# A change to a kernel

A Trainium2 kernel in raw Bass for eight cores. Each change is traced through the code before it is run; then its result is given, and at the end why.

## The inputs

From the reference program:

~~~python
kernel_name = 'mk_prb_d1_jaxref_1024_aeea22'
def setup_inputs(seed: int = 0):
    np.random.seed(seed)
    _w = jnp.asarray
    def _L0_attn_setup():
        import jax, jax.numpy as jnp
        import numpy as np
        NUM_HEADS = 16
        ENCODER_DIM = 1024
        HEAD_DIM = ENCODER_DIM // NUM_HEADS
        BATCH, SEQ_LEN = (2, 2048)
        def alibi_slopes(num_heads):
            x = (2.0 ** 8) ** (1.0 / num_heads)
            return jnp.asarray([1.0 / x ** (i + 1) for i in range(num_heads)], dtype=jnp.float32)
        key = jax.random.key(seed)
        ks = jax.random.split(key, 9)
        d = ENCODER_DIM
        s = 0.02
        return {'inputs': jax.random.normal(ks[0], (BATCH, SEQ_LEN, d), dtype=jnp.float32), 'Wq': jax.random.normal(ks[1], (d, d), dtype=jnp.float32) * s, 'bq': jax.random.normal(ks[2], (d,), dtype=jnp.float32) * s, 'Wk': jax.random.normal(ks[3], (d, d), dtype=jnp.float32) * s, 'bk': jax.random.normal(ks[4], (d,), dtype=jnp.float32) * s, 'Wv': jax.random.normal(ks[5], (d, d), dtype=jnp.float32) * s, 'bv': jax.random.normal(ks[6], (d,), dtype=jnp.float32) * s, 'Wo': jax.random.normal(ks[7], (d, d), dtype=jnp.float32) * s, 'bo': jax.random.normal(ks[8], (d,), dtype=jnp.float32) * s}
    _L0_attn_in = _L0_attn_setup()
    def _L0_ffn_setup():
        import jax, jax.numpy as jnp
        import numpy as np
        D_IN, D_HID = (1024, 4096)
        def _ternary(key, shape):
            return jax.random.randint(key, shape, -1, 2).astype(jnp.float32)
        def _tlin(x, w, s):
            return jnp.einsum('bsi,oi->bso', x, w) * s
        key = jax.random.key(seed)
        ks = jax.random.split(key, 12)
        inv = lambda fan: 1.0 / np.sqrt(fan).astype(np.float32)
        return {'x': jax.random.normal(ks[0], (4, 2048, D_IN), dtype=jnp.float32), 'w1_w': _ternary(ks[1], (D_HID, D_IN)), 'w1_s': jax.random.uniform(ks[2], (D_HID,), dtype=jnp.float32) * inv(D_IN), 'w2_w': _ternary(ks[3], (D_HID, D_IN)), 'w2_s': jax.random.uniform(ks[4], (D_HID,), dtype=jnp.float32) * inv(D_IN), 'h1_w': _ternary(ks[5], (D_HID, D_HID)), 'h1_s': jax.random.uniform(ks[6], (D_HID,), dtype=jnp.float32) * inv(D_HID), 'h2_w': _ternary(ks[7], (D_HID, D_HID)), 'h2_s': jax.random.uniform(ks[8], (D_HID,), dtype=jnp.float32) * inv(D_HID), 'w3_w': _ternary(ks[9], (D_IN, D_HID)), 'w3_s': jax.random.uniform(ks[10], (D_IN,), dtype=jnp.float32) * inv(D_HID)}
    _L0_ffn_in = _L0_ffn_setup()
    _d = {
        "L0_attn_inputs": _L0_attn_in["inputs"],
        "L0_attn_Wq": _L0_attn_in["Wq"],
        "L0_attn_bq": _L0_attn_in["bq"],
        "L0_attn_Wk": _L0_attn_in["Wk"],
        "L0_attn_bk": _L0_attn_in["bk"],
        "L0_attn_Wv": _L0_attn_in["Wv"],
        "L0_attn_bv": _L0_attn_in["bv"],
        "L0_attn_Wo": _L0_attn_in["Wo"],
        "L0_attn_bo": _L0_attn_in["bo"],
        "L0_ffn_w1_w": _L0_ffn_in["w1_w"],
        "L0_ffn_w1_s": _L0_ffn_in["w1_s"],
        "L0_ffn_w2_w": _L0_ffn_in["w2_w"],
        "L0_ffn_w2_s": _L0_ffn_in["w2_s"],
        "L0_ffn_h1_w": _L0_ffn_in["h1_w"],
        "L0_ffn_h1_s": _L0_ffn_in["h1_s"],
        "L0_ffn_h2_w": _L0_ffn_in["h2_w"],
        "L0_ffn_h2_s": _L0_ffn_in["h2_s"],
        "L0_ffn_w3_w": _L0_ffn_in["w3_w"],
        "L0_ffn_w3_s": _L0_ffn_in["w3_s"],
    }
    _x0 = _d["L0_attn_inputs"]
    _d["L0_attn_inputs"] = jax.random.normal(jax.random.fold_in(jax.random.key(seed), 1), (4, 4096, 1024), dtype=_x0.dtype)
    del _x0
    return _d
~~~

## The kernel

This version passes the check below. Parts that the changes do not touch are left out, as marked.

~~~python
import math
from contextlib import ExitStack
import numpy as np
import concourse.bass as bass
import concourse.mybir as mybir
from concourse.bass_utils import run_bass_kernel_spmd
F32 = mybir.dt.float32
BF16 = mybir.dt.bfloat16
AF = mybir.ActivationFunctionType
ALU = mybir.AluOpType
B, S, E, H, D = 4, 4096, 1024, 16, 64
DH, QC, NKT = 4096, 2048, 32
THRESH = 64.0
EPS = 1e-5
_xb = (2.0 ** 8) ** (1.0 / H)
SLOPES32 = [float(np.float32(1.0 / _xb ** (i + 1))) for i in range(H)]
def _kt0(h):
    lo = 3968.0 - THRESH / SLOPES32[h]
    return 0 if lo <= 0 else min(NKT - 1, int(math.ceil(lo / 128.0)))
KT0 = [_kt0(h) for h in range(H)]
NP = H // 2
PK0 = [min(KT0[2 * P], KT0[2 * P + 1]) for P in range(NP)]
P0 = [min(P for P in range(NP) if PK0[P] <= kt) for kt in range(NKT)]
KOFF = [sum(NKT - PK0[p] for p in range(P)) * 128 for P in range(NP)]
NPT = sum(NKT - k for k in PK0)
VOFF = [sum(NP - P0[k] for k in range(kt)) * 130 for kt in range(NKT)]
PAIR_ORDER = [7, 0, 6, 1, 5, 2, 4, 3]
BASE = 16512
XN_AT, XIN_AT, V_AT, K_AT, Q_AT, TAB_AT = 0, 65536, 81888, 116224, 150016, 182784
DYN_AT = TAB_AT + 3840
TOK = [(0, 342), (1024, 1366), (684, 1708)]
HN = [342, 342, 340]
A_SZ = 16 * 342 * 2
RAW_AT, T_AT, G_AT, X_AT = 76608, 92992, 125824, 169600
SLOT_OF = [i % 7 if i < 14 else (i - 14) % 3 for i in range(NKT)]
SLOT_NEXT = [next((j for j in range(i + 1, NKT) if SLOT_OF[j] == SLOT_OF[i]), None) for i in range(NKT)]
SLOT_USE = [sum(SLOT_OF[j] == SLOT_OF[i] for j in range(i + 1)) for i in range(NKT)]
def v_units(kt, hf):
    pa = max(P0[kt], 4 * hf)
    return [("V", kt, pa, 4 * hf + 4)] if pa < 4 * hf + 4 else []
def k_units(c, hf):
    return [("K", P, c, 0) for P in range(4 * hf + 3, 4 * hf - 1, -1) if PK0[P] < 4 * c + 4]
def tile_units(kt):
    u = v_units(kt, 1) + v_units(kt, 0)
    return u + k_units(kt // 4, 1) + k_units(kt // 4, 0) if kt % 4 == 0 else u
AFTER = [[] for _ in range(NKT)]
# ... lines 47 to 50 left out
for _i in range(6, NKT):
    AFTER[_i] = tile_units(33 - _i)
AFTER[31] = AFTER[31] + tile_units(1) + tile_units(0)
UNITS = [u for a in AFTER for u in a]
UNIT0 = [sum(len(a) for a in AFTER[:i]) for i in range(NKT)]
NU = len(UNITS)
V_DONE = {kt: max(n for n, u in enumerate(UNITS) if u[0] == "V" and u[1] == kt) + 1 for kt in range(NKT)}
BATCHES = [[(qc, P, k) for k in range(kt, min(kt + 2, NKT))]
           for qc in range(4) for P in PAIR_ORDER for kt in range(PK0[P], NKT, 2)]
NB = len(BATCHES)
def sides(P, kt):
    return [s for s in (0, 1) if kt >= KT0[2 * P + s]]
N0 = {}
_n = 0
for _b in BATCHES:
    for _ev in _b:
        N0[_ev] = _n
        _n += len(sides(_ev[1], _ev[2]))
NS = _n
GROUP = {(qc, P): qc * NP + k for qc in range(4) for k, P in enumerate(PAIR_ORDER)}
G_END = {GROUP[qc, P]: N0[qc, P, NKT - 1] + len(sides(P, NKT - 1)) for qc in range(4) for P in range(NP)}
G_OF = {GROUP[k]: k for k in GROUP}
G_BATCH = {GROUP[qc, P]: b + 1 for b, evs in enumerate(BATCHES) for qc, P, kt in evs if kt == NKT - 1}
G_DONE = {b: g for g, b in G_BATCH.items()}
M_OF, M_TR = {}, {}
_m = 0
for _b in range(NB + 2):
    for _ev in BATCHES[_b] if _b < NB else ():
        for _k in range(len(sides(_ev[1], _ev[2]))):
            M_OF[N0[_ev] + _k] = _m
            _m += 1
    if _b - 1 in G_DONE:
        M_TR[G_DONE[_b - 1]] = _m
        _m += 1
NM = _m
def filler_order():
    fill, ffn = [], [(k, u) for u in range(128) for k in ("w1", "w2")]
    urgent, todo = [], 0
    for b in range(NB):
        if b - 4 in G_DONE and G_DONE[b - 4] % NP == NP - 1:
            urgent += [("wo", G_DONE[b - 4] // NP * 8 + fo) for fo in range(8)]
        if urgent:
            fill.append(urgent.pop(0))
        else:
            fill.append(ffn[todo])
            todo += 1
    return fill + ffn[todo:] + [("wo", 24 + fo) for fo in range(8)]
FILL = filler_order()
NF = len(FILL)
FIDX = {t: f for f, t in enumerate(FILL)}
F_BANKS = [[6, 7][f % 2] if f < NB else [6, 7, 0, 1, 2, 5][(f - NB) % 6] for f in range(NF)]
F_LAST = {bk: max(f for f in range(NF) if F_BANKS[f] == bk) for bk in (0, 1, 2, 5, 6, 7)}
F_PREV = [max([g for g in range(f) if F_BANKS[g] == F_BANKS[f]], default=None) for f in range(NF)]
def store_pieces(tc):
    got = []
    for p in range(3):
        for t in range(2):
            a, b = max(tc * 512, TOK[p][t]), min(tc * 512 + 512, TOK[p][t] + HN[p])
            if a < b:
                got.append((p, t, a, b))
    return got
def u_of(u):
    return u // 2, 2 * (u // 64) + u % 2
HO_CNT = [sum(len(store_pieces(u_of(v)[1])) for v in range(u % 3, u + 1, 3)) for u in range(128)]
HO_END = [[HO_CNT[max(v for v in range(64 * T + 64) if v % 3 == k)] for k in range(3)] for T in range(2)]
def ac_of(w):
    return w % 2 if w < 24 else w - 24
AC_CNT = [sum(ac_of(v) == ac_of(w) for v in range(w + 1)) for w in range(32)]
LAYERS = [(p, y, j) for p in range(3) for y, m in ((0, 16), (1, 16), (2, 4)) for j in range(m)]
NJ = len(LAYERS)
JOF = {k: J for J, k in enumerate(LAYERS)}
HCNT = [sum(LAYERS[i][1] < 2 for i in range(J)) for J in range(NJ)]
OPS = ["h11", "h21", "h22", "t1", "t2", "t3", "t4"]
PRODUCTS = ["h11", "h21", "t4", "t2", "t3", "t1", "h22"]
C11, U2, U3, C21, U4, C22, C12 = range(7)
FREES = [None, C11, C21, U2, U3, C22, C12]
RESULTS = [("c11", C11, 0, 0), ("c21", C21, 1, 0), ("c22", C22, 1, 1), ("c12", C12, 0, 1)]
def build_nc():
    nc = bass.Bass("TRN2", target_bir_lowering=False)
    es = ExitStack()
    xk = nc.dram_tensor("xk", [NKT, 128, E], F32, kind="ExternalInput").ap()
    xT = nc.dram_tensor("xT", [8, 128, QC], F32, kind="ExternalInput").ap()
    WD = {n: nc.dram_tensor(n, [E, E], F32, kind="ExternalInput").ap() for n in ("Wq", "Wk", "Wv", "Wo")}
    cvec = nc.dram_tensor("cvec", [128, 200], F32, kind="ExternalInput").ap()
    w12 = nc.dram_tensor("w12", [32, 128, 2, 8, 128], F32, kind="ExternalInput").ap()
    h1sl = nc.dram_tensor("h1sl", [32, 128, 32, 128], F32, kind="ExternalInput").ap()
    h2sl = nc.dram_tensor("h2sl", [32, 128, 32, 128], F32, kind="ExternalInput").ap()
    w3sl = nc.dram_tensor("w3sl", [8, 128, 32, 128], F32, kind="ExternalInput").ap()
    out = nc.dram_tensor("out", [8, 128, QC], F32, kind="ExternalOutput").ap()
    h_d = nc.dram_tensor("h_d", [3, 2, 128, 32, 342], BF16, kind="Internal").ap()
    w3_d = nc.dram_tensor("w3_d", [8, 128, 32, 128], BF16, kind="Internal").ap()
    nc.alloc_sbuf_tensor("arena", [128, 106368], BF16)
    def sb(name, shape, dt, at):
        return nc.alloc_sbuf_tensor_at(name, shape, dt, offset=BASE + at).ap()
    XN = sb("XN", [128, 2, 2, 8, 1024], BF16, XN_AT)
    V = sb("V", [128, NPT * 130], BF16, V_AT)
    K = sb("K", [128, NPT * 128], BF16, K_AT)
    Q = sb("Q", [128, 4, 8, 512], BF16, Q_AT)
    Wk = sb("Wk", [128, 8, 1024], BF16, Q_AT)
    Wv = sb("Wv", [128, 8, 1024], BF16, Q_AT + 16384)
    cv = sb("cv", [128, 200], F32, TAB_AT)
    p2 = sb("p2", [128, 512], F32, TAB_AT + 800)
    ws = sb("ws", [128, 64], F32, TAB_AT + 2848)
    idb = sb("idb", [128, 128], BF16, TAB_AT + 3104)
    st = sb("st", [128, 4, 16], F32, TAB_AT + 3360)
    eps = sb("eps", [128, 1], F32, TAB_AT + 3616)
    xin = [sb(f"xin{i}", [128, 1024], F32, DYN_AT + 4096 * i if i < 3 else XIN_AT + 2048 + 4096 * (i - 3))
           for i in range(7)]
    xnb = [sb(f"xnb{i}", [128, 1024], BF16, DYN_AT + 12288 + 2048 * i if i < 2 else XIN_AT) for i in range(3)]
    idf = sb("idf", [128, 128], F32, DYN_AT + 24576)
    XV = [sb(f"XV{i}", [128, 8, 128], BF16, DYN_AT + 16384 + 2048 * i) for i in range(4)]
    Wq = sb("Wq", [128, 8, 1024], BF16, 49152)
    eT = [sb(f"eT{i}", [128, 512], BF16, DYN_AT + 1024 * i if i < 6 else 47104 + 1024 * (i - 6)) for i in range(8)]
    C = [sb(f"C{i}", [128, 4, 2, 64], BF16, DYN_AT + 6144 + 1024 * i) for i in range(2)]
    RC = sb("RC", [128, 2, 2, 4], F32, DYN_AT + 8192)
    TH = [sb(f"TH{i}", [128, 512], F32, DYN_AT + 14336 + 2048 * i) for i in range(2)]
    HO = [sb(f"HO{i}", [128, 512], BF16, DYN_AT + 18432 + 1024 * i) for i in range(3)]
    AC = [sb(f"AC{i}", [128, 512], F32, DYN_AT + 21504 + 2048 * i if i < 2 else 32768 + 2048 * (i - 2))
          for i in range(8)]
    W12 = [sb(f"W12{i}", [128, 2, 8, 128], BF16, 32768 + 4096 * i) for i in range(3)]
    Wo = sb("Wo", [128, 8, 1024], BF16, 49152)
    SETS = [{k: sb("B" + k, [128, 16, 342], BF16, at) for k, at in (
        ("t2", T_AT), ("t4", T_AT + A_SZ), ("t3", T_AT + 2 * A_SZ), ("h11", G_AT), ("h21", G_AT + A_SZ),
        ("h22", G_AT + 2 * A_SZ), ("t1", G_AT + 3 * A_SZ))},
        {k: sb("A" + k, [128, 16, 342], BF16, A_SZ * i) for i, k in enumerate(OPS)}]
    QW = {k: [sb(f"W{k}{i}", [128, 16, 128], BF16, at) for i, at in enumerate(two)] for k, two in (
        ("11", (RAW_AT, DYN_AT + 9632)), ("12", (RAW_AT + 4096, DYN_AT + 13728)),
# ... lines 178 to 180 left out
    R = {k: sb("R" + k, [128, 342], F32, DYN_AT + 1376 * i)
         for i, k in enumerate(("p1", "u2", "u3", "c11", "c12", "c21", "c22"))}
    TF = [sb(f"TF{i}", [128, 342], F32, TAB_AT + 800 + 1376 * i) for i in range(2)]
    PS2 = [nc.alloc_psum_tensor(f"PS{i}", [128, 1024], F32).ap() for i in range(4)]
    BK = [PS2[i // 2][:, (i % 2) * 512:(i % 2 + 1) * 512] for i in range(8)]
    def sem(n):
        return es.enter_context(nc.semaphore(n))
# ... lines 188 to 193 left out
    l_ho = [sem(f"l_ho{i}") for i in range(3)]
    l_ac = [sem(f"l_ac{i}") for i in range(8)]
    l_g = [sem(f"l_g{i}") for i in range(8)]
    l_cp = sem("l_cp")
    l_w3 = [sem(f"l_w3{i}") for i in range(8)]
    l_q = {k: [sem(f"l_q{k}{i}") for i in range(2)] for k in QW}
    l_o = [sem(f"l_o{i}") for i in range(4)]
    s_idf, s_sel, s_idb = sem("s_idf"), sem("s_sel"), sem("s_idb")
    s_bn, s_ag, s_sd, s_rc, s_ap = sem("s_bn"), sem("s_ag"), sem("s_sd"), sem("s_rc"), sem("s_ap")
    s_tr, s_ev, s_xv, s_u, s_ue = sem("s_tr"), sem("s_ev"), sem("s_xv"), sem("s_u"), sem("s_ue")
    s_tab, s_ones = sem("s_tab"), sem("s_ones")
    s_q, s_qa, s_qd = sem("s_q"), sem("s_qa"), sem("s_qd")
    s_qk, s_exp, s_av, s_ca, s_cb = sem("s_qk"), sem("s_exp"), sem("s_av"), sem("s_ca"), sem("s_cb")
    s_rd, s_tp = sem("s_rd"), sem("s_tp")
    s_f, s_th, s_tm, s_fd = sem("s_f"), sem("s_th"), sem("s_tm"), sem("s_fd")
    s_gs, s_pr, s_sm, s_p1, s_cm = sem("s_gs"), sem("s_pr"), sem("s_sm"), sem("s_p1"), sem("s_cm")
    s_ac, s_df, s_ct = sem("s_ac"), sem("s_df"), sem("s_ct")
    ones = V.rearrange("p (t s c) -> p t s c", s=2, c=65)[:, :, :, 64:65]
    RING = [0, 1, 2, 5]
    def side_bank(s):
        return BK[3 + s][:, 0:260].rearrange("p (b c) -> p b c", c=65)
    def own(d, qc):
        return XN[:, 0, qc // 2, d, (qc % 2) * 512:(qc % 2 + 1) * 512]
    def xn_at(kt):
        c0 = (kt % 16) * 64
        return XN[:, :, kt // 16, :, c0:c0 + 64]
    def unit_bank(n):
        return 3 + n % 5
    def q_evict_count(m, par):
        return sum(PAIR_ORDER[v % 8] % 2 == par for v in range(m + 1))
    Q_LAST = {unit_bank(NU + m): m for m in range(27, 32)}
    def operands(p, y):
        return SETS[(p + y) % 2]
    def arrived(e, k, J):
        e.wait_ge(l_q[k][J % 2], 16 * (J // 2 + 1))
    def tensor_program(e):
        e.wait_ge(s_idb, 1)
        for i in range(NKT):
# ... lines 232 to 235 left out
            for d in range(8):
                t = e.transpose(pt[:, d * 128:(d + 1) * 128], xnb[i % 3][:, d * 128:(d + 1) * 128], idb[:, :])
            t.then_inc(s_tr, 1)
            for n, (kind, a, b, c) in enumerate(AFTER[i], UNIT0[i]):
                bank = BK[unit_bank(n)]
                if n >= 5:
                    e.wait_ge(s_ue, n - 4)
                if kind == "V":
                    kt, pa, pb = a, b, c
                    e.wait_ge(l_wv[pa // 4], 16)
                    e.wait_ge(s_xv, 32 - kt)
                    for d in range(8):
# ... lines 248 to 259 left out
                t.then_inc(s_u, 1)
        def q_evicted(m):
            if PAIR_ORDER[m % 8] % 2 == 0:
                e.wait_ge(s_qa, q_evict_count(m, 0))
            else:
                e.wait_ge(s_qd, q_evict_count(m, 1))
        e.wait_ge(l_wq, 16)
        for m in range(32):
            qc, P = m // 8, PAIR_ORDER[m % 8]
            if m < 5:
                e.wait_ge(s_ue, NU + m - 4)
            else:
                q_evicted(m - 5)
# ... lines 273 to 276 left out
        def fill(f, lo, hi):
            kind, k = FILL[f]
            bank = BK[F_BANKS[f]]
            if lo == 0:
# ... lines 281 to 286 left out
                if kind == "wo" and k % 8 == 0:
                    e.wait_ge(l_wo, 16)
                    e.wait_ge(s_exp, M_TR[k + 7] + 1)
            for i in range(lo, hi):
                if kind == "wo":
                    qc, fo = k // 8, k % 8
                    t = e.matmul(bank, Wo[:, i, fo * 128:(fo + 1) * 128], Q[:, qc, i, :], start=(i == 0), stop=(i == 7))
                else:
                    j, tc = u_of(k)
                    t = e.matmul(bank, W12[j % 3][:, 0 if kind == "w1" else 1, i, :], own(i, tc),
                                 start=(i == 0), stop=(i == 7))
            if hi == 8:
                t.then_inc(s_f, 1)
        def scores(qc, P, kt):
            n = N0[qc, P, kt]
            ko = KOFF[P] + (kt - PK0[P]) * 128
            if kt == PK0[P]:
                q_evicted(8 * qc + PAIR_ORDER.index(P))
            if n >= 4:
                e.wait_ge(s_exp, M_OF[n] + len(sides(P, kt)) - 4)
            elif n == 2:
                q_evicted(Q_LAST[5])
            for k, s in enumerate(sides(P, kt)):
                e.matmul(BK[RING[M_OF[n + k] % 4]], K[64 * s:64 * s + 64, ko:ko + 128],
                         Q[64 * s:64 * s + 64, qc, P, :], start=True, stop=True,
                         tile_position=(64 * s, 0)).then_inc(s_qk, 1)
        def values(qc, P, kt):
            n, g = N0[qc, P, kt], GROUP[qc, P]
            for k, s in enumerate(sides(P, kt)):
                first = kt == KT0[2 * P + s]
                e.wait_ge(s_exp, M_OF[n + k] + 1)
                if first and g:
                    e.wait_ge((s_ca, s_cb)[s], g)
                elif first:
                    q_evicted(Q_LAST[3 + s])
                vo = VOFF[kt] + (P - P0[kt]) * 130 + 65 * s
                for qb in range(4):
                    t = e.matmul(side_bank(s)[:, qb, :], eT[(n + k) % 8][:, 128 * qb:128 * qb + 128], V[:, vo:vo + 65],
                                 start=(first and qb == 0), stop=(kt == NKT - 1), skip_group_check=True)
                t.then_inc(s_av, 1)
        def transposed(g):
            e.wait_ge(s_exp, M_TR[g] - 3)
            e.wait_ge(s_cb, g + 1)
            bank = BK[RING[M_TR[g] % 4]].bitcast(BF16)
            for qb in range(4):
                t = e.transpose(bank[:, 128 * qb:128 * qb + 128], C[g % 2][:, qb, :, :].rearrange("p s r -> p (s r)"), idb[:, :])
            t.then_inc(s_tp, 1)
        e.wait_ge(s_ones, 3)
        e.wait_ge(s_ue, NU)
        for b in range(NB + 1):
            prev = BATCHES[b - 1] if b else []
            if b < NB:
                for ev in BATCHES[b]:
                    scores(*ev)
                fill(b, 0, 4)
# ... lines 342 to 353 left out
        transposed(31)
        e.wait_ge(s_exp, NM)
        for f in range(NB + 2, NF):
            fill(f, 0, 8)
        for J, (p, y, j) in enumerate(LAYERS):
            n, ops = HN[p], operands(p, y)
            W = [QW[k][J % 2] for k in ("11", "12", "22")] + [X2, QW["21"][J % 2], X1, QW["12"][J % 2]]
            for r in range(7):
                q = 7 * J + r
                bank = BK[q % 8]
                if q < 8:
                    if q in F_LAST:
                        e.wait_ge(s_fd, F_LAST[q] + 1)
                    else:
                        e.wait_ge((s_ca, s_cb)[q - 3], 32)
                elif (q - 8) % 7 == 0:
                    e.wait_ge(s_p1, (q - 8) // 7 + 1)
                else:
                    e.wait_ge(s_cm, (q - 8) // 7 * 7 + FREES[(q - 8) % 7] + 1)
                if r < 3:
                    arrived(e, ("11", "12", "22")[r], J)
                else:
                    e.wait_ge(s_sm, 8 * J + (4, 6, 2, 8)[r - 3])
                if j == 0 and y == 0:
                    if r < 2:
                        e.wait_ge(l_g[2 + 4 * r], 16 * (p + 1))
# ... lines 380 to 389 left out
    def scalar_program(e):
        def deviation(i):
            s = st[:, i % 4, :]
            e.wait_ge(s_ag, i + 1)
            e.activation(s[:, 14:15], s[:, 13:14], AF.Sqrt, bias=eps[:, 0:1], scale=1.0).then_inc(s_sd, 1)
        e.wait_ge(l_cv, 16)
        for i in range(3):
            deviation(i)
        for i in range(NKT):
            if i + 3 < NKT:
                deviation(i + 3)
            e.wait_ge(s_tr, i + 1)
            e.copy(xn_at(31 - i).rearrange("p h d r -> p d h r"),
                   BK[i % 2].bitcast(BF16).rearrange("p (d h r) -> p d h r", h=2, r=64)).then_inc(s_ev, 1)
            for n, (kind, a, b, c) in enumerate(AFTER[i], UNIT0[i]):
                bank = BK[unit_bank(n)]
                e.wait_ge(s_u, n + 1)
                if kind == "V":
                    kt, pa, m = a, b, c - b
                    vo = VOFF[kt] + (pa - P0[kt]) * 130
                    e.copy(V[:, vo:vo + m * 130].rearrange("p (m c) -> p m c", c=65)[:, :, 0:64],
                           bank[:, 0:m * 128].rearrange("p (m r) -> p m r", r=64)).then_inc(s_ue, 1)
                else:
                    P, cb = a, b
                    t0, t1 = max(4 * cb, PK0[P]), 4 * cb + 4
                    ko, w = KOFF[P] + (t0 - PK0[P]) * 128, (t1 - t0) * 128
                    e.activation(K[:, ko:ko + w].rearrange("p (t h r) -> p h t r", h=2, r=64),
                                 bank[:, 0:w].rearrange("p (h t r) -> p h t r", h=2, r=64), AF.Identity,
                                 bias=cv[:, P:P + 1], scale=1.0).then_inc(s_ue, 1)
        e.wait_ge(s_u, NU)
        for m in range(32):
            qc, P = m // 8, PAIR_ORDER[m % 8]
            if P % 2 == 0:
                e.wait_ge(s_q, m + 1)
                e.activation(Q[:, qc, P, :], BK[unit_bank(NU + m)], AF.Identity, bias=cv[:, 8 + P:9 + P],
                             scale=1.0).then_inc(s_qa, 1)
        def gate(f):
            kind, k = FILL[f]
            if kind == "w1":
                j, tc = u_of(k)
                e.wait_ge(s_f, f + 1)
                if k >= 2:
                    e.wait_ge(s_fd, FIDX["w2", k - 2] + 1)
                e.activation(TH[k % 2][:, :], BK[F_BANKS[f]], AF.Tanh, bias=0.0,
                             scale=ws[:, j % 32:j % 32 + 1]).then_inc(s_th, 1)
        e.wait_ge(s_q, 32)
        e.wait_ge(s_tab, 1)
        def context(g):
            qc, P = G_OF[g]
            e.wait_ge(s_tp, g + 1)
            e.activation(Q[:, qc, P, :], BK[RING[M_TR[g] % 4]].bitcast(BF16)[:, 0:512], AF.Identity,
                         bias=cv[:, 144 + P:145 + P], scale=1.0).then_inc(s_exp, 1)
        for b in range(NB + 1):
            if b < NB:
                for qc, P, kt in BATCHES[b]:
                    n = N0[qc, P, kt]
                    for k, s in enumerate(sides(P, kt)):
                        h = 2 * P + s
                        e.wait_ge(s_qk, n + k + 1)
                        e.activation(eT[(n + k) % 8][:, :], BK[RING[M_OF[n + k] % 4]], AF.Exp,
                                     bias=p2[:, h * 32 + kt:h * 32 + kt + 1], scale=0.125).then_inc(s_exp, 1)
            if b - 1 in G_DONE:
                context(G_DONE[b - 1])
            if b < NB:
                gate(b)
        gate(NB)
        gate(NB + 1)
        context(31)
        for f in range(NB + 2, NF - 8):
            gate(f)
        def result(J, r):
            p, y, j = LAYERS[J]
            name, of, hf, t = RESULTS[r]
            n, R_ = HN[p], R[RESULTS[r][0]]
            e.wait_ge(s_cm, 7 * J + of + 1)
            if y < 2:
                c0 = (80, 112)[y] + j + 16 * hf
                e.activation(R_[:, 0:n], R_[:, 0:n], AF.Gelu, bias=0.0, scale=cv[:, c0:c0 + 1]).then_inc(s_ac, 1)
            else:
                c0 = 160 + j + 4 * hf
                e.activation(R_[:, 0:n], R_[:, 0:n], AF.Identity, bias=0.0, scale=cv[:, c0:c0 + 1]).then_inc(s_ac, 1)
        for J, (p, y, j) in enumerate(LAYERS):
            n, into = HN[p], operands(p, y + 1)
# ... lines 473 to 475 left out
            else:
                e.wait_ge(s_av, NS)
            e.copy(R["p1"][:, 0:n], BK[7 * J % 8][:, 0:n]).then_inc(s_p1, 1)
            for r in range(4):
                result(J, r)
                if y < 2 and r < 3:
                    e.wait_ge(s_ac, 4 * J + r + 1)
                    e.copy(into[("h11", "h21", "h22")[r]][:, j, 0:n], R[RESULTS[r][0]][:, 0:n]).then_inc(s_ct, 1)
            if y < 2:
                e.wait_ge(s_df, 4 * HCNT[J] + 1)
                e.copy(into["t3"][:, j, 0:n], TF[0][:, 0:n]).then_inc(s_ct, 1)
                e.wait_ge(s_df, 4 * HCNT[J] + 3)
                e.copy(into["t2"][:, j, 0:n], TF[1][:, 0:n]).then_inc(s_ct, 1)
    def vector_program(e):
        def statistics(i):
            s, x = st[:, i % 4, :], xin[SLOT_OF[i]]
            e.wait_ge(l_x[SLOT_OF[i]], 16 * SLOT_USE[i])
            if i >= 4:
                e.wait_ge(s_ap, i - 3)
            e.bn_stats(s[:, 0:6], x[:, 0:512])
            e.bn_stats(s[:, 6:12], x[:, 512:1024]).then_inc(s_bn, 1)
            e.wait_ge(s_bn, i + 1)
            e.bn_aggr(s[:, 12:14], s[:, 0:12]).then_inc(s_ag, 1)
        def normalise(i):
            s = st[:, i % 4, :]
            e.wait_ge(s_sd, i + 1)
            e.reciprocal(s[:, 15:16], s[:, 14:15]).then_inc(s_rc, 1)
            e.wait_ge(s_rc, i + 1)
            if i >= 3:
                e.wait_ge(s_tr, i - 2)
            e.tensor_scalar(xnb[i % 3][:, :], xin[SLOT_OF[i]][:, :], s[:, 12:13], s[:, 15:16],
                            ALU.subtract, ALU.mult).then_inc(s_ap, 1)
        def ones_at(k0, k1):
            return ones[:, VOFF[k0] // 130:VOFF[k1] // 130, :, :]
        e.memset(eps[:, :], EPS)
        e.memset(idf[:, :], 1.0).then_inc(s_idf, 1)
        for i in range(3):
            statistics(i)
        for i in range(2):
            normalise(i)
        for i in range(NKT):
            if i + 3 < NKT:
                statistics(i + 3)
            if i + 2 < NKT:
                normalise(i + 2)
            if i == 14:
                e.memset(ones_at(0, 3), 1.0).then_inc(s_ones, 1)
            if i == 1:
                e.memset(ones[:, VOFF[3] // 130:, :, :], 1.0).then_inc(s_ones, 1)
                e.wait_ge(l_cv, 16)
                for h in range(H):
                    e.tensor_scalar(p2[:, h * 32:(h + 1) * 32], cv[:, 168:200], -4095.0, SLOPES32[h],
                                    ALU.add, ALU.mult)
                e.tensor_scalar(ws[:, 0:32], cv[:, 16:48], 0.5, None, ALU.mult).then_inc(s_ones, 1)
                e.wait_ge(s_ones, 2)
                e.tensor_tensor(ws[:, 32:64], ws[:, 0:32], cv[:, 48:80], ALU.mult).then_inc(s_tab, 1)
        e.wait_ge(s_u, NU)
        for m in range(32):
            qc, P = m // 8, PAIR_ORDER[m % 8]
            if P % 2 == 1:
                e.wait_ge(s_q, m + 1)
                e.tensor_scalar(Q[:, qc, P, :], BK[unit_bank(NU + m)], cv[:, 8 + P:9 + P], None,
                                ALU.add).then_inc(s_qd, 1)
        def normalised(g):
            e.wait_ge(s_av, G_END[g])
            if g >= 2:
                e.wait_ge(s_tp, g - 1)
            for s in range(2):
                e.reciprocal(RC[:, g % 2, s, :], side_bank(s)[:, :, 64]).then_inc(s_rd, 1)
            for s in range(2):
                e.wait_ge(s_rd, 2 * g + s + 1)
                e.tensor_tensor(C[g % 2][:, :, s, :], side_bank(s)[:, :, 0:64],
                                RC[:, g % 2, s, :].unsqueeze(2).to_broadcast([128, 4, 64]), ALU.mult
                                ).then_inc((s_ca, s_cb)[s], 1)
        def finish_fill(f):
            kind, k = FILL[f]
            bank = BK[F_BANKS[f]]
            if kind == "w1":
                e.wait_ge(s_th, k + 1)
                e.scalar_tensor_tensor(TH[k % 2][:, :], TH[k % 2][:, :], 1.0, bank, ALU.add, ALU.mult).then_inc(s_fd, 1)
            elif kind == "w2":
                hid = u_of(k)[0] % 32
# ... lines 558 to 561 left out
                e.scalar_tensor_tensor(HO[k % 3][:, :], bank, ws[:, 32 + hid:33 + hid], TH[k % 2][:, :],
                                       ALU.mult, ALU.mult).then_inc(s_fd, 1)
            else:
                fo, a = k % 8, ac_of(k)
                e.wait_ge(s_f, f + 1)
                if AC_CNT[k] > 1:
                    e.wait_ge(l_ac[a], 16 * (AC_CNT[k] - 1))
                e.tensor_scalar(AC[a][:, :], bank, cv[:, 152 + fo:153 + fo], None, ALU.add).then_inc(s_fd, 1)
        e.wait_ge(s_q, 32)
        for b in range(NB + 1):
# ... lines 572 to 575 left out
        def operand_sums(p, k):
# ... lines 577 to 579 left out
            if what == 0:
                e.wait_ge(l_g[0 + half], 16 * (p + 1))
                e.wait_ge(l_g[4 + half], 16 * (p + 1))
                e.tensor_tensor(ops["t3"][:, c, :], h22, h12, ALU.subtract).then_inc(s_gs, 1)
            elif what == 1:
                e.wait_ge(l_g[2 + half], 16 * (p + 1))
                e.wait_ge(s_gs, 16 * p + k - 3)
                e.tensor_tensor(ops["t2"][:, c, :], ops["t3"][:, c, :], h11, ALU.add).then_inc(s_gs, 1)
            elif what == 2:
                e.wait_ge(l_g[6 + half], 16 * (p + 1))
                e.wait_ge(s_gs, 16 * p + k - 3)
                e.tensor_tensor(ops["t4"][:, c, :], ops["t2"][:, c, :], h21, ALU.subtract).then_inc(s_gs, 1)
            else:
                e.wait_ge(s_gs, 16 * p + k - 11)
                e.tensor_tensor(ops["t1"][:, c, :], h12, h11, ALU.subtract).then_inc(s_gs, 1)
        e.wait_ge(s_av, NS)
        for f in range(NB, NF):
            finish_fill(f)
            operand_sums(0, f - NB)
        def half_sum(J, k, h):
# ... lines 600 to 604 left out
            if k == 1:
                if h == 0:
# ... lines 607 to 610 left out
                    else:
                        e.wait_ge(s_f, NF)
                e.tensor_tensor(s1, w21, w22, ALU.add).then_inc(s_sm, 1)
            elif k == 2:
                if h == 0:
# ... lines 616 to 618 left out
                e.wait_ge(s_sm, 8 * J + 1 + h)
                e.tensor_tensor(s2, s1, w11, ALU.subtract).then_inc(s_sm, 1)
            elif k == 3:
                e.tensor_tensor(w21, w11, w21, ALU.subtract).then_inc(s_sm, 1)
            else:
                if h == 0:
                    arrived(e, "12", J)
                    e.wait_ge(s_pr, 7 * J + 2)
                e.wait_ge(s_sm, 8 * J + 3 + h)
                e.tensor_tensor(w12_, w12_, s2, ALU.subtract).then_inc(s_sm, 1)
        def combine(J, dst, a, prod, op):
            n = HN[LAYERS[J][0]]
            bank = BK[(7 * J + prod) % 8]
            e.wait_ge(s_pr, 7 * J + prod + 1)
            e.tensor_tensor(R[dst][:, 0:n], R[a][:, 0:n], bank[:, 0:n], op).then_inc(s_cm, 1)
        def result_used(J, r):
            if LAYERS[J][1] == 2:
                e.wait_ge(l_o[r], 16 * (J + 1 - HCNT[J]))
            elif r < 3:
                e.wait_ge(s_ct, 5 * HCNT[J] + r + 1)
            else:
                e.wait_ge(s_df, 4 * HCNT[J] + 2)
# ... lines 641 to 643 left out
        for J, (p, y, j) in enumerate(LAYERS):
            n, c, into = HN[p], 7 * J, operands(p, y + 1)
            extra = iter(range(16)) if y == 2 and p < 2 else iter(())
            def some(m):
                for _ in range(m):
                    k = next(extra_all, None)
                    if k is not None:
                        operand_sums(p + 1, k)
# ... lines 652 to 688 left out
            if y < 2:
# ... lines 690 to 693 left out
                if d:
                    e.wait_ge(s_ct, 5 * HCNT[J])
                e.tensor_tensor(t3, h22, h12, ALU.subtract).then_inc(s_df, 1)
                e.tensor_tensor(into["t1"][:, j, 0:n], h12, h11, ALU.subtract).then_inc(s_df, 1)
                e.wait_ge(s_df, d + 1)
                e.tensor_tensor(t2, t3, h11, ALU.add).then_inc(s_df, 1)
                e.wait_ge(s_df, d + 3)
                e.tensor_tensor(into["t4"][:, j, 0:n], t2, h21, ALU.subtract).then_inc(s_df, 1)
            half_sum(J + 1, 2, 1)
            if y == 2 and j == 3:
                some(16)
    def gpsimd_program(e):
# ... lines 706 to 710 left out
        def load_kv_weights(hf):
            c = slice(512 * hf, 512 * hf + 512)
            e.dma_start(Wv[:, :, c], WD["Wv"][:, c].rearrange("(d p) j -> p d j", p=128)).then_inc(l_wv[hf], 16)
            e.dma_start(Wk[:, :, c], WD["Wk"][:, c].rearrange("(d p) j -> p d j", p=128)).then_inc(l_wk[hf], 16)
# ... lines 715 to 728 left out
        def load_gated(j):
            e.dma_start(W12[j % 3][:, :, :, :], w12[j % 32]).then_inc(l_w12[j % 3], 16)
# ... lines 731 to 735 left out
        def load_quarter(k, J):
            _, y, j = LAYERS[J]
            slab = (h1sl, h2sl, w3_d)[y][j + (int(k[0]) - 1) * (16, 16, 4)[y]]
            if y == 2:
                e.wait_ge(l_w3[j + (int(k[0]) - 1) * 4], 16)
            c = 16 * (int(k[1]) - 1)
            e.dma_start(QW[k][J % 2][:, :, :], slab[:, c:c + 16, :]).then_inc(l_q[k][J % 2], 16)
        def after_fill(f):
# ... lines 744 to 751 left out
            elif kind == "wo":
# ... lines 753 to 755 left out
                e.dma_start(out[k % 8][:, k // 8 * 512:k // 8 * 512 + 512], AC[ac_of(k)][:, :],
                            accum_op=ALU.add).then_inc(l_ac[ac_of(k)], 16)
        for b in range(NB + 1):
            if b in G_DONE and G_OF[G_DONE[b]] == (3, 4):
# ... lines 760 to 764 left out
        for f in range(NB, NF):
            after_fill(f)
        e.wait_ge(s_f, NF)
        e.wait_ge(s_fd, NF)
        for q in range(3):
            e.wait_ge(l_ho[q], 16 * HO_END[1][q])
# ... lines 771 to 774 left out
        def store_result(J, r):
            p, y, j = LAYERS[J]
            if y == 2:
                name, _, hf, t = RESULTS[r]
                e.wait_ge(s_ac, 4 * J + r + 1)
                e.dma_start(out[j + 4 * hf][:, TOK[p][t]:TOK[p][t] + HN[p]], R[name][:, 0:HN[p]],
                            accum_op=ALU.add).then_inc(l_o[r], 16)
        for J in range(NJ):
            if J + 2 < NJ:
# ... lines 784 to 799 left out
        def load_x(i):
            e.dma_start(xin[SLOT_OF[i]][:, :], xk[31 - i]).then_inc(l_x[SLOT_OF[i]], 16)
# ... lines 802 to 816 left out
        def after_fill(f):
            kind, k = FILL[f]
            if kind == "w2":
                j, tc = u_of(k)
                e.wait_ge(s_fd, f + 1)
                for p, t, a, b in store_pieces(tc):
                    e.dma_start(h_d[p][t][:, j % 32, a - TOK[p][t]:b - TOK[p][t]],
                                HO[k % 3][:, a - tc * 512:b - tc * 512]).then_inc(l_ho[k % 3], 16)
        def load_gated_values(p):
            ops = operands(p, 0)
            for half in range(2):
                c = slice(8 * half, 8 * half + 8)
                for q, (k, hf, t) in enumerate((("t1", 0, 1), ("h11", 0, 0), ("h22", 1, 1), ("h21", 1, 0))):
                    e.dma_start(ops[k][:, c, 0:HN[p]], h_d[p][t][:, 16 * hf + 8 * half:16 * hf + 8 * half + 8, 0:HN[p]]
                                ).then_inc(l_g[2 * q + half], 16)
# ... lines 832 to 854 left out
        def _(e):
            sync_program(e)
        @blk.gpsimd
        def _(e):
            gpsimd_program(e)
        @blk.tensor
        def _(e):
            tensor_program(e)
        @blk.scalar
        def _(e):
            scalar_program(e)
        @blk.vector
        def _(e):
            vector_program(e)
    es.close()
    return nc
def own_rows(par):
    return (np.arange(NKT)[:, None] * 128 + par * 64 + np.arange(64)[None, :]).reshape(-1)
# ... lines 873 to 875 left out
    def col(n, k):
        return np.asarray(ins[n], f32).reshape(k, 128).T
    def slab(w):
        o, i = w.shape
        return np.ascontiguousarray(np.asarray(w, f32).reshape(o // 128, 128, i // 128, 128).transpose(0, 3, 2, 1))
# ... lines 881 to 904 left out
def kernel(**inputs):
    in_maps = make_inputs(inputs)
    nc = build_nc()
    res = run_bass_kernel_spmd(nc, in_maps, core_ids=list(range(8)))
    o = np.empty((B, S, E), dtype=np.float32)
    for c in range(8):
        o[c // 2, own_rows(c % 2)] = res.results[c]["out"].reshape(E, QC).T
    return o
~~~

## The check

Each version is built for the chip and then run in the instruction-level simulator with its race detector on. The run must end, and the outputs must be finite and agree with the reference within bounds. A version can fail by a data race, a semaphore race, a deadlock, NaN or inf, wrong values, a read of memory that it has not written, or a refusal by the build. The simulator fills memory that was never written with NaN and refuses most reads of bytes that still belong to an earlier tile.

## Change 1, to the kernel above

~~~diff
--- before.py
+++ after.py
@@ -23,10 +23,10 @@
 P0 = [min(P for P in range(NP) if PK0[P] <= kt) for kt in range(NKT)]
 KOFF = [sum(NKT - PK0[p] for p in range(P)) * 128 for P in range(NP)]
 NPT = sum(NKT - k for k in PK0)
-VOFF = [sum(NP - P0[k] for k in range(kt)) * 130 for kt in range(NKT)]
+VOFF = [sum(NP - P0[k] for k in range(kt)) * 132 for kt in range(NKT)]
 PAIR_ORDER = [7, 0, 6, 1, 5, 2, 4, 3]
 BASE = 16512
-XN_AT, XIN_AT, V_AT, K_AT, Q_AT, TAB_AT = 0, 65536, 81888, 116224, 150016, 182784
+XN_AT, XIN_AT, V_AT, K_AT, Q_AT, TAB_AT = 0, 65536, 81376, 116224, 150016, 182784
 DYN_AT = TAB_AT + 3840
 TOK = [(0, 342), (1024, 1366), (684, 1708)]
 HN = [342, 342, 340]
@@ -72,13 +72,21 @@
 G_OF = {GROUP[k]: k for k in GROUP}
 G_BATCH = {GROUP[qc, P]: b + 1 for b, evs in enumerate(BATCHES) for qc, P, kt in evs if kt == NKT - 1}
 G_DONE = {b: g for g, b in G_BATCH.items()}
-M_OF, M_TR = {}, {}
-_m = 0
+EXPS, PAIR_OF, M_OF, M_TR = [], {}, {}, {}
+_m = _x = 0
 for _b in range(NB + 2):
+    _got = []
     for _ev in BATCHES[_b] if _b < NB else ():
-        for _k in range(len(sides(_ev[1], _ev[2]))):
-            M_OF[N0[_ev] + _k] = _m
-            _m += 1
+        _k = len(sides(_ev[1], _ev[2]))
+        if _k == 1 and _got and _got[-1][1] == 1:
+            _got[-1][1] = 2
+        else:
+            _got.append([N0[_ev], _k])
+    EXPS.append(_got)
+    for _n0, _k in _got:
+        for _i in range(_k):
+            M_OF[_n0 + _i], PAIR_OF[_n0 + _i] = _m, (_x, _i)
+        _m, _x = _m + 1, _x + 1
     if _b - 1 in G_DONE:
         M_TR[G_DONE[_b - 1]] = _m
         _m += 1
@@ -98,8 +106,8 @@
 FILL = filler_order()
 NF = len(FILL)
 FIDX = {t: f for f, t in enumerate(FILL)}
-F_BANKS = [[6, 7][f % 2] if f < NB else [6, 7, 0, 1, 2, 5][(f - NB) % 6] for f in range(NF)]
-F_LAST = {bk: max(f for f in range(NF) if F_BANKS[f] == bk) for bk in (0, 1, 2, 5, 6, 7)}
+F_BANKS = [[6, 7][f % 2] if f < NB else [6, 7, 0, 1, 2, 3][(f - NB) % 6] for f in range(NF)]
+F_LAST = {bk: max(f for f in range(NF) if F_BANKS[f] == bk) for bk in (0, 1, 2, 3, 6, 7)}
 F_PREV = [max([g for g in range(f) if F_BANKS[g] == F_BANKS[f]], default=None) for f in range(NF)]
 def store_pieces(tc):
     got = []
@@ -143,7 +151,7 @@
     def sb(name, shape, dt, at):
         return nc.alloc_sbuf_tensor_at(name, shape, dt, offset=BASE + at).ap()
     XN = sb("XN", [128, 2, 2, 8, 1024], BF16, XN_AT)
-    V = sb("V", [128, NPT * 130], BF16, V_AT)
+    V = sb("V", [128, NPT * 132], BF16, V_AT)
     K = sb("K", [128, NPT * 128], BF16, K_AT)
     Q = sb("Q", [128, 4, 8, 512], BF16, Q_AT)
     Wk = sb("Wk", [128, 8, 1024], BF16, Q_AT)
@@ -160,9 +168,10 @@
     idf = sb("idf", [128, 128], F32, DYN_AT + 24576)
     XV = [sb(f"XV{i}", [128, 8, 128], BF16, DYN_AT + 16384 + 2048 * i) for i in range(4)]
     Wq = sb("Wq", [128, 8, 1024], BF16, 49152)
-    eT = [sb(f"eT{i}", [128, 512], BF16, DYN_AT + 1024 * i if i < 6 else 47104 + 1024 * (i - 6)) for i in range(8)]
+    eT = [sb(f"eT{i}", [128, 1024], BF16, DYN_AT + 2048 * i if i < 3 else 47104) for i in range(4)]
     C = [sb(f"C{i}", [128, 4, 2, 64], BF16, DYN_AT + 6144 + 1024 * i) for i in range(2)]
     RC = sb("RC", [128, 2, 2, 4], F32, DYN_AT + 8192)
+    DN = sb("DN", [128, 2, 2, 4], F32, DYN_AT + 8256)
     TH = [sb(f"TH{i}", [128, 512], F32, DYN_AT + 14336 + 2048 * i) for i in range(2)]
     HO = [sb(f"HO{i}", [128, 512], BF16, DYN_AT + 18432 + 1024 * i) for i in range(3)]
     AC = [sb(f"AC{i}", [128, 512], F32, DYN_AT + 21504 + 2048 * i if i < 2 else 32768 + 2048 * (i - 2))
@@ -201,17 +210,23 @@
     s_idf, s_sel, s_idb = sem("s_idf"), sem("s_sel"), sem("s_idb")
     s_bn, s_ag, s_sd, s_rc, s_ap = sem("s_bn"), sem("s_ag"), sem("s_sd"), sem("s_rc"), sem("s_ap")
     s_tr, s_ev, s_xv, s_u, s_ue = sem("s_tr"), sem("s_ev"), sem("s_xv"), sem("s_u"), sem("s_ue")
-    s_tab, s_ones = sem("s_tab"), sem("s_ones")
+    s_p2, s_tab, s_ones, s_hi, s_den = sem("s_p2"), sem("s_tab"), sem("s_ones"), sem("s_hi"), sem("s_den")
     s_q, s_qa, s_qd = sem("s_q"), sem("s_qa"), sem("s_qd")
     s_qk, s_exp, s_av, s_ca, s_cb = sem("s_qk"), sem("s_exp"), sem("s_av"), sem("s_ca"), sem("s_cb")
-    s_rd, s_tp = sem("s_rd"), sem("s_tp")
+    s_dn, s_rd, s_tp = sem("s_dn"), sem("s_rd"), sem("s_tp")
     s_f, s_th, s_tm, s_fd = sem("s_f"), sem("s_th"), sem("s_tm"), sem("s_fd")
     s_gs, s_pr, s_sm, s_p1, s_cm = sem("s_gs"), sem("s_pr"), sem("s_sm"), sem("s_p1"), sem("s_cm")
     s_ac, s_df, s_ct = sem("s_ac"), sem("s_df"), sem("s_ct")
-    ones = V.rearrange("p (t s c) -> p t s c", s=2, c=65)[:, :, :, 64:65]
-    RING = [0, 1, 2, 5]
+    F = p2.rearrange("p (h k) -> p h k", k=NKT)
+    def v_at(kt, P):
+        return VOFF[kt] + (P - P0[kt]) * 132
     def side_bank(s):
-        return BK[3 + s][:, 0:260].rearrange("p (b c) -> p b c", c=65)
+        return BK[4 + s][:, 0:264].rearrange("p (b c) -> p b c", c=66)
+    def tile_at(n):
+        return BK[M_OF[n] % 2 * 2 + PAIR_OF[n][1]]
+    def exp_at(n):
+        x, i = PAIR_OF[n]
+        return eT[x % 4][:, 512 * i:512 * i + 512]
     def own(d, qc):
         return XN[:, 0, qc // 2, d, (qc % 2) * 512:(qc % 2 + 1) * 512]
     def xn_at(kt):
@@ -302,12 +317,12 @@
             ko = KOFF[P] + (kt - PK0[P]) * 128
             if kt == PK0[P]:
                 q_evicted(8 * qc + PAIR_ORDER.index(P))
-            if n >= 4:
-                e.wait_ge(s_exp, M_OF[n] + len(sides(P, kt)) - 4)
+            if M_OF[n] >= 2:
+                e.wait_ge(s_exp, M_OF[n] - 1)
             elif n == 2:
-                q_evicted(Q_LAST[5])
+                q_evicted(Q_LAST[3])
             for k, s in enumerate(sides(P, kt)):
-                e.matmul(BK[RING[M_OF[n + k] % 4]], K[64 * s:64 * s + 64, ko:ko + 128],
+                e.matmul(tile_at(n + k), K[64 * s:64 * s + 64, ko:ko + 128],
                          Q[64 * s:64 * s + 64, qc, P, :], start=True, stop=True,
                          tile_position=(64 * s, 0)).then_inc(s_qk, 1)
         def values(qc, P, kt):
@@ -318,20 +333,20 @@
                 if first and g:
                     e.wait_ge((s_ca, s_cb)[s], g)
                 elif first:
-                    q_evicted(Q_LAST[3 + s])
-                vo = VOFF[kt] + (P - P0[kt]) * 130 + 65 * s
+                    q_evicted(Q_LAST[4 + s])
+                vo = v_at(kt, P) + 66 * s
                 for qb in range(4):
-                    t = e.matmul(side_bank(s)[:, qb, :], eT[(n + k) % 8][:, 128 * qb:128 * qb + 128], V[:, vo:vo + 65],
+                    t = e.matmul(side_bank(s)[:, qb, :], exp_at(n + k)[:, 128 * qb:128 * qb + 128], V[:, vo:vo + 66],
                                  start=(first and qb == 0), stop=(kt == NKT - 1), skip_group_check=True)
                 t.then_inc(s_av, 1)
         def transposed(g):
-            e.wait_ge(s_exp, M_TR[g] - 3)
+            e.wait_ge(s_exp, M_TR[g] - 1)
             e.wait_ge(s_cb, g + 1)
-            bank = BK[RING[M_TR[g] % 4]].bitcast(BF16)
+            bank = BK[M_TR[g] % 2 * 2].bitcast(BF16)
             for qb in range(4):
                 t = e.transpose(bank[:, 128 * qb:128 * qb + 128], C[g % 2][:, qb, :, :].rearrange("p s r -> p (s r)"), idb[:, :])
             t.then_inc(s_tp, 1)
-        e.wait_ge(s_ones, 3)
+        e.wait_ge(s_den, 32)
         e.wait_ge(s_ue, NU)
         for b in range(NB + 1):
             prev = BATCHES[b - 1] if b else []
@@ -365,7 +380,7 @@
                     if q in F_LAST:
                         e.wait_ge(s_fd, F_LAST[q] + 1)
                     else:
-                        e.wait_ge((s_ca, s_cb)[q - 3], 32)
+                        e.wait_ge((s_ca, s_cb)[q - 4], 32)
                 elif (q - 8) % 7 == 0:
                     e.wait_ge(s_p1, (q - 8) // 7 + 1)
                 else:
@@ -401,14 +416,21 @@
             e.wait_ge(s_tr, i + 1)
             e.copy(xn_at(31 - i).rearrange("p h d r -> p d h r"),
                    BK[i % 2].bitcast(BF16).rearrange("p (d h r) -> p d h r", h=2, r=64)).then_inc(s_ev, 1)
+            if i == 1:
+                e.wait_ge(s_p2, 16)
+                e.activation(p2[:, :], p2[:, :], AF.Exp, bias=0.0, scale=1.0).then_inc(s_tab, 1)
+            if i == 2:
+                e.wait_ge(s_tab, 1)
             for n, (kind, a, b, c) in enumerate(AFTER[i], UNIT0[i]):
                 bank = BK[unit_bank(n)]
                 e.wait_ge(s_u, n + 1)
                 if kind == "V":
                     kt, pa, m = a, b, c - b
-                    vo = VOFF[kt] + (pa - P0[kt]) * 130
-                    e.copy(V[:, vo:vo + m * 130].rearrange("p (m c) -> p m c", c=65)[:, :, 0:64],
-                           bank[:, 0:m * 128].rearrange("p (m r) -> p m r", r=64)).then_inc(s_ue, 1)
+                    for k in range(2 * m):
+                        vo, h = v_at(kt, pa) + 66 * k, 2 * pa + k
+                        t = e.activation(V[:, vo:vo + 64], bank[:, 64 * k:64 * k + 64], AF.Identity, bias=0.0,
+                                         scale=F[:, h, kt:kt + 1])
+                    t.then_inc(s_ue, 1)
                 else:
                     P, cb = a, b
                     t0, t1 = max(4 * cb, PK0[P]), 4 * cb + 4
@@ -433,21 +455,18 @@
                 e.activation(TH[k % 2][:, :], BK[F_BANKS[f]], AF.Tanh, bias=0.0,
                              scale=ws[:, j % 32:j % 32 + 1]).then_inc(s_th, 1)
         e.wait_ge(s_q, 32)
-        e.wait_ge(s_tab, 1)
+        e.wait_ge(s_tab, 2)
         def context(g):
             qc, P = G_OF[g]
             e.wait_ge(s_tp, g + 1)
-            e.activation(Q[:, qc, P, :], BK[RING[M_TR[g] % 4]].bitcast(BF16)[:, 0:512], AF.Identity,
+            e.activation(Q[:, qc, P, :], BK[M_TR[g] % 2 * 2].bitcast(BF16)[:, 0:512], AF.Identity,
                          bias=cv[:, 144 + P:145 + P], scale=1.0).then_inc(s_exp, 1)
         for b in range(NB + 1):
             if b < NB:
-                for qc, P, kt in BATCHES[b]:
-                    n = N0[qc, P, kt]
-                    for k, s in enumerate(sides(P, kt)):
-                        h = 2 * P + s
-                        e.wait_ge(s_qk, n + k + 1)
-                        e.activation(eT[(n + k) % 8][:, :], BK[RING[M_OF[n + k] % 4]], AF.Exp,
-                                     bias=p2[:, h * 32 + kt:h * 32 + kt + 1], scale=0.125).then_inc(s_exp, 1)
+                for n, k in EXPS[b]:
+                    e.wait_ge(s_qk, n + k)
+                    e.activation(eT[PAIR_OF[n][0] % 4][:, 0:512 * k], PS2[M_OF[n] % 2][:, 0:512 * k], AF.Exp,
+                                 bias=0.0, scale=0.125).then_inc(s_exp, 1)
             if b - 1 in G_DONE:
                 context(G_DONE[b - 1])
             if b < NB:
@@ -505,8 +524,6 @@
                 e.wait_ge(s_tr, i - 2)
             e.tensor_scalar(xnb[i % 3][:, :], xin[SLOT_OF[i]][:, :], s[:, 12:13], s[:, 15:16],
                             ALU.subtract, ALU.mult).then_inc(s_ap, 1)
-        def ones_at(k0, k1):
-            return ones[:, VOFF[k0] // 130:VOFF[k1] // 130, :, :]
         e.memset(eps[:, :], EPS)
         e.memset(idf[:, :], 1.0).then_inc(s_idf, 1)
         for i in range(3):
@@ -518,17 +535,23 @@
                 statistics(i + 3)
             if i + 2 < NKT:
                 normalise(i + 2)
-            if i == 14:
-                e.memset(ones_at(0, 3), 1.0).then_inc(s_ones, 1)
             if i == 1:
-                e.memset(ones[:, VOFF[3] // 130:, :, :], 1.0).then_inc(s_ones, 1)
                 e.wait_ge(l_cv, 16)
                 for h in range(H):
                     e.tensor_scalar(p2[:, h * 32:(h + 1) * 32], cv[:, 168:200], -4095.0, SLOPES32[h],
-                                    ALU.add, ALU.mult)
+                                    ALU.add, ALU.mult).then_inc(s_p2, 1)
                 e.tensor_scalar(ws[:, 0:32], cv[:, 16:48], 0.5, None, ALU.mult).then_inc(s_ones, 1)
-                e.wait_ge(s_ones, 2)
+                e.wait_ge(s_ones, 1)
                 e.tensor_tensor(ws[:, 32:64], ws[:, 0:32], cv[:, 48:80], ALU.mult).then_inc(s_tab, 1)
+        e.wait_ge(s_tab, 1)
+        e.wait_ge(s_tr, NKT)
+        for kt in range(NKT):
+            cols = V[:, v_at(kt, P0[kt]):v_at(kt, NP)].rearrange("p (h c) -> p h c", c=66)
+            e.tensor_copy(cols[:, :, 64], F[:, 2 * P0[kt]:16, kt]).then_inc(s_hi, 1)
+        for kt in range(NKT):
+            cols = V[:, v_at(kt, P0[kt]):v_at(kt, NP)].rearrange("p (h c) -> p h c", c=66)
+            e.wait_ge(s_hi, kt + 1)
+            e.tensor_tensor(cols[:, :, 65], F[:, 2 * P0[kt]:16, kt], cols[:, :, 64], ALU.subtract).then_inc(s_den, 1)
         e.wait_ge(s_u, NU)
         for m in range(32):
             qc, P = m // 8, PAIR_ORDER[m % 8]
@@ -541,7 +564,10 @@
             if g >= 2:
                 e.wait_ge(s_tp, g - 1)
             for s in range(2):
-                e.reciprocal(RC[:, g % 2, s, :], side_bank(s)[:, :, 64]).then_inc(s_rd, 1)
+                e.tensor_reduce(DN[:, g % 2, s, :], side_bank(s)[:, :, 64:66], mybir.AxisListType.X, ALU.add).then_inc(s_dn, 1)
+            for s in range(2):
+                e.wait_ge(s_dn, 2 * g + s + 1)
+                e.reciprocal(RC[:, g % 2, s, :], DN[:, g % 2, s, :]).then_inc(s_rd, 1)
             for s in range(2):
                 e.wait_ge(s_rd, 2 * g + s + 1)
                 e.tensor_tensor(C[g % 2][:, :, s, :], side_bank(s)[:, :, 0:64],
~~~

### Trace

1. Hunks in diff order.
- `VOFF` stride 130 → 132; `V_AT` 81888 → 81376.
- `EXPS`, `PAIR_OF`, `M_OF`, `M_TR`: one exp now covers up to two score tiles.
- `F_BANKS`, `F_LAST`: bank 5 → bank 3.
- `V` is wider; `eT` becomes four tiles of 1024; `DN` is new at DYN_AT + 8256.
- New semaphores `s_p2`, `s_hi`, `s_den`, `s_dn`. `ones` and `RING` go; `F`, `v_at`, `tile_at`, `exp_at` arrive. Side banks become 4 and 5, with 66 columns.
- Tensor: waits in `scores`, `values`, `transposed`; `s_den` replaces `s_ones`; late banks.
- Scalar: in-place Exp of `p2`, V scaled by `F`, paired Exp, `s_tab` wait of 2.
- Vector: memsets removed, `s_p2` added, denominator columns written, `DN` reduction added.

2. V space. Slopes are 2^(-(i+1)/2), so KT0 = 31, 30, 30, 29, 29, 27, 26, 23, 20, 15, 9, 0, 0, 0, 0, 0 and PK0 = 30, 29, 27, 23, 15, 0, 0, 0. NPT = 2+3+5+9+17+96 = 132. V takes 132·132·2 = 34848 bytes, and 81376 + 34848 = 116224 = `K_AT`. It fits exactly.

3. Does V meet a live `xin`? `xin6` is at 65536 + 2048 + 12288 = 79872 and ends at 83968, so it overlaps the first 2592 bytes of V, which is 1296 elements. kt 0 to 2 hold 3·396 = 1188, so kt 3 now reaches into it too. Slot 6 serves i = 6 and 13 only. `tile_units(33 - _i)` writes kt 3 at i = 30, behind `s_tr` and the unit chain. The denominator columns follow `e.wait_ge(s_tr, NKT)`. Transpose 13 needs `normalise(13)`, so slot 6 is long dead. Closed.

4. Other space. `eT` 0–2 fill DYN_AT to +6144, where `C` begins; `eT3` is 47104–49152, between the end of `W12` (45056) and `Wo`. `RC` is 64 bytes and ends at 8256; `DN` ends at 8320. `R["c22"]` starts at 8256, but `combine` writes it on the vector queue, after the last reciprocal, whose increment `normalised` waits for. Closed.

5. Score banks. The first batch is (0, 7, 0) and (0, 7, 1), both two-sided: n = 0 gets M 0, banks 0 and 1; n = 2 gets M 1, banks 2 and 3, with `q_evicted(Q_LAST[3])`. The next event has M 2 and waits for `s_exp` ≥ 1, so exp 0 has left its banks. For general M the wait is M − 1, which covers index M − 2, the last user of that pair. `transposed` waits `M_TR[g] - 1`, by the same count. Two merged singles have consecutive n, share M and take banks `PAIR_OF` 0 and 1. The scalar order, `EXPS[b]` then `context`, matches the numbering. Closed.

6. `eT` reuse. A batch has at most two events, hence at most two exps, so exp x overwrites a tile of batch b − 2 or older. Its `s_qk` wait follows scores(b). Where values(b − 1) is issued is partly in left-out lines; `prev = BATCHES[b - 1]` places it in iteration b, so values(b − 2) precede scores(b). The Trainium skill's TensorE page says matmuls complete in program order. No fault in the printed lines.

7. Legality of the wide exp. It reads 1024 fp32 across two banks of `PS2` on ScalarE; the Trainium skill's advanced details page says one instruction may read several PSUM banks. The write is bf16 to SBUF. `values` accumulates 66·4 = 264 columns in one bank, with `start` only at the first.

8. Numbers. `F` is exp(slope·(key − 4095)) ≤ 1, underflowing to 0 at worst, while recent keys keep the denominator positive. The two columns hold bf16(F) and its remainder, and `tensor_reduce` adds them in fp32. V·F in bf16 has the usual relative rounding. `F[:, 2 * P0[kt]:16, kt]` has 16 − 2·P0 columns, as does `cols`. No wrong value here if `F` is final when read.

9. Is `F` final when read? The writers of `p2`: sixteen vector `tensor_scalar` instructions raise `s_p2` to 16; scalar at i = 1 waits `s_p2` 16 and runs `e.activation(p2[:, :], p2[:, :], AF.Exp, ...).then_inc(s_tab, 1)`. At i = 2 scalar does `e.wait_ge(s_tab, 1)`, meant to see that Exp finish before V units use `F[:, h, kt:kt + 1]` as scale.
But vector also increments the semaphore: `e.tensor_tensor(ws[:, 32:64], ...).then_inc(s_tab, 1)`, after waiting only for `s_ones` 1. Between the sixteenth `s_p2` increment and that instruction stands one small `ws` multiply.

10. Does anything order the two increments? Vector's path is `p2` writes → `ws[:, 0:32]` → `s_ones` → `s_tab`. Scalar's is `s_p2` 16 → Exp → `s_tab`. Neither waits for the other. Scalar's Exp handles 512 elements; vector's two instructions handle 32 each. The value 1 can come from either, and probably from vector first.
Then the i = 2 wait passes while the Exp may be in flight. A V unit's scale would read `p2` with no completion behind it; issue order on scalar does not close that, since the Trainium skill's VectorE page records a ScalarE accumulator read stale as the next op's scale without a semaphore.

11. The second wait of this kind: vector, before the denominator columns, does `e.wait_ge(s_tab, 1)`, which its own `ws` increment can meet. `e.wait_ge(s_tr, NKT)` follows, much later in time, and may order the data through `s_ev`; that tensor wait is in left-out lines. The semaphore condition may still be ambiguous. Only scalar's later `e.wait_ge(s_tab, 2)` needs both increments.

12. Did the earlier code share a semaphore so? `s_tab` had one incrementer there, and two-engine signals have separate names, `s_qa` and `s_qd`. So this sharing is new.

13. Deadlock at i = 1? Vector's `normalise(3)` needs `s_sd` 4, given by `deviation(3)` at scalar i = 0, and `s_tr` 1; neither needs the new Exp. `s_den` 32 needs only transposes and `s_tab`. V units before i = 2 would lack the wait; `AFTER[0..5]` is left out.

14. Late banks: `F_LAST` has 0, 1, 2, 3, 6, 7; q = 4 and 5 use `(s_ca, s_cb)[q - 4]`, matching `side_bank`. `DN` is guarded by `s_dn` 2g + s + 1. Closed.

15. Weighing. The shared `s_tab` has two unordered incrementers on different engines and waits for the intermediate value 1; this holds on every schedule and is met at the start of the V phase. The possible consequence is a race on `p2`, which ranks second because it depends on timing. The forecast is a semaphore race on `s_tab`.

Verdict before the run: it fails with a semaphore race (chance of passing: 6 in 100).

### Result

The version failed with a data race.

~~~text
RaceCondition: Single-core race (core 0)
READ(p2_50) without proper synchronization with prior op WRITE(p2_50) which is Activation instruction #8, but this READ is only synchronized with Activation instructions through #5.
Prior Instruction I-26517 : ACT Activation out=[dt.float32@p2_50_set:[[512, 128], [1, 512]]] in=[dt.float32@p2_50_set:[[512, 128], [1, 512]], 0, 1, 0] func=ActivationFunctionType.Exp  update:S[s_tab]++1
Current Instruction I-26524 : ACT Activation out=[dt.bfloat16@V_44_set+16896:[[17424, 128], [1, 64]]] in=[dt.float32@PS1_set+512:[[1024, 128], [1, 64]], 0, dt.float32@p2_50_set+287:[[512, 128], [1, 1]], 0] func=ActivationFunctionType.Identity 
~~~

## Trying a fix

Steps 9 and 10 found it: `s_tab` 1 can come from the `ws` product. I-26517 is the `p2` Exp, Activation #8; I-26524 reads `p2` at 287, head 8 of kt 31. Count 17 on `s_p2` can stand for the Exp alone, also in step 11's wait.

~~~diff
--- before.py
+++ after.py
@@ -419,7 +419,7 @@
             if i == 1:
                 e.wait_ge(s_p2, 16)
-                e.activation(p2[:, :], p2[:, :], AF.Exp, bias=0.0, scale=1.0).then_inc(s_tab, 1)
+                e.activation(p2[:, :], p2[:, :], AF.Exp, bias=0.0, scale=1.0).then_inc(s_p2, 1)
             if i == 2:
-                e.wait_ge(s_tab, 1)
+                e.wait_ge(s_p2, 17)
             for n, (kind, a, b, c) in enumerate(AFTER[i], UNIT0[i]):
                 bank = BK[unit_bank(n)]
@@ -456,5 +456,5 @@
                              scale=ws[:, j % 32:j % 32 + 1]).then_inc(s_th, 1)
         e.wait_ge(s_q, 32)
-        e.wait_ge(s_tab, 2)
+        e.wait_ge(s_tab, 1)
         def context(g):
             qc, P = G_OF[g]
@@ -544,5 +544,5 @@
                 e.wait_ge(s_ones, 1)
                 e.tensor_tensor(ws[:, 32:64], ws[:, 0:32], cv[:, 48:80], ALU.mult).then_inc(s_tab, 1)
-        e.wait_ge(s_tab, 1)
+        e.wait_ge(s_p2, 17)
         e.wait_ge(s_tr, NKT)
         for kt in range(NKT):
~~~

Sixteen vector increments precede the scalar wait for 16, and the Exp that follows it gives the 17th, so both waits for 17 mean a finished Exp. `s_tab` again counts only the `ws` product. The wait for 16 is safe because the 17th increment is ordered after it. No new cycle appears. What remains is a second fault in the score banks, `eT` reuse or left-out lines. Chance of passing: 84 in 100.

The patched version passed the check.

The pass confirms that an Exp counted apart from the `ws` product closes the race; the patched version was not run on a chip. It cures the fault: 17 on `s_p2` can only follow the finished Exp, and the paired Exp and scaled V stay. No run tested the vector wait for 17 alone, nor the drop from 2 to 1 on `s_tab`; that 1 still stands for the finished `ws` product.

## Why change 1 failed

A wait for at least a count proves only what every way of reaching that count includes. An increment that such a wait did not count is safe if ordered after the wait or after the counted increments; here the fault is that vector's increment alone met scalar's wait, which so proved nothing of the Exp. The message adds that a shared queue is not enough: a scalar read of what an earlier scalar instruction wrote needs that write's completion.

Before the change vector alone wrote `p2` and raised `s_tab`, and scalar's V copies took no scale from `p2`.

On a chip the harm is unclear. The Trainium skill's VectorE page measures a ScalarE accumulator output read stale as the very next op's `scale`, but here a Sqrt and a copy stand between (not run).

The trace in hindsight. Step 15 went wrong. Steps 9 and 10 had reached the fault, including the V unit whose scale reads `p2` "with no completion behind it". Step 15 then ranked the ambiguous wait first and the race second "because it depends on timing".

It assumed, unchecked, that both increments are unordered with scalar's wait at i = 2; but `deviation(5)`, ahead of that wait, waits for `s_ag` 6, which vector raises after the `ws` product. The message reports only the data race; whether the semaphore check would also have objected is not shown.

The printed code pointed to the read. Step 10's own sizes make vector's increment the likely first one, and `scale=F[:, h, kt:kt + 1]` reads right behind the wait.

Step 11's second suspicion, vector's own increment meeting its `s_tab` wait, is removed in the patched version, which waits for 17 on `s_p2` there; no run shows whether it was a fault by itself. The recounted numbers in steps 2 to 5 hold.

To carry over. When a change adds a second engine's increment to a semaphore, check each wait for an intermediate count: if the other engine alone can meet it, follow it to the data read behind it and, unless something else orders that read, forecast a race on that data too, same-engine reads included.
